# A change to a kernel

A Trainium2 kernel in raw Bass. Each change is traced through the code before it is run; then its result is given, and at the end why.

## The inputs

From the reference program:

~~~python
kernel_name = 'mk_vit_tower_cls_d1_tok_img1024_r4_459782'
~~~

The reference program's inputs, by name, type and shape:

~~~text
x: float32 [16, 96, 96, 3]
cls_tok: float32 [1, 1, 256]
L0_tok_W_proj: float32 [256, 768]
L0_tok_b_proj: float32 [256]
L0_tok_pos_emb: float32 [36, 256]
L0_attn_W_qkv: float32 [256, 768]
L0_attn_b_qkv: float32 [768]
L0_attn_W_out: float32 [256, 256]
L0_attn_b_out: float32 [256]
L0_ffn_w_red: float32 [256, 16]
L0_ffn_wg: float32 [8, 16]
L0_ffn_w1: float32 [8, 256, 1024]
L0_ffn_b1: float32 [8, 1024]
L0_ffn_w2: float32 [8, 1024, 256]
L0_ffn_b2: float32 [8, 256]
~~~

## The kernel

This version passes the check below.

~~~python
from contextlib import ExitStack
import numpy as np
import concourse.bass as bass
from concourse import mybir
ALU = mybir.AluOpType
ACT = mybir.ActivationFunctionType
F32 = mybir.dt.float32
BF16 = mybir.dt.bfloat16
U32 = mybir.dt.uint32
I32 = mybir.dt.int32
AX = mybir.AxisListType
B, PATCHES, D, HEADS, DH = 16, 36, 256, 16, 16
S = PATCHES + 1
T = B * S
P = 128
NT = -(-T // P)
TP = NT * P
TAIL = T - (NT - 1) * P
PD = 768
KE = PD // P
KD = D // P
HH = HEADS // KD
HS = HH * S
PAIRS = B // 2
UNITS = PAIRS * KD
ROW_B = 64
ROWS = ROW_B + S
GH = 3
CH = -(-HH // GH)
GS = GH * S
VW = DH + 1
VI = HEADS * VW
E, F = 8, 1024
FT = F // P
SLOTS = E * P
OVF = (T + E * (P - 1)) // P - E
RING = 4
EPS = 1e-5
FAR = 4096.0
NOROW = 1024
_F = {}
_at = 0
for _name, _n in (("ident", P), ("kmask", HH), ("vmask", 2 * HEADS), ("revidx", E), ("keyoff", NT),
                  ("valid", NT), ("thr", OVF), ("tri", E * E), ("tilenum", OVF), ("pow", 2),
                  ("iota", SLOTS)):
    _F[_name] = (_at, _at + _n)
    _at += _n
NF = _at
_B = {}
_at = 0
for _name, _n in (("ident", ROW_B), ("causal", HS), ("ones", P), ("before", P), ("token", 3 * NT)):
    _B[_name] = (_at, _at + _n)
    _at += _n
NB = _at
PROJ_AT = {2 * (-(-min(P * (j + 1), T) // (2 * S)) - 1) + 1 + 4: j for j in range(NT)}
STEPS = max(PROJ_AT) + 4
def constants():
    cf = np.zeros((P, NF), np.float32)
    p = np.arange(P)
    def put(name, v):
        a, b = _F[name]
        cf[:, a:b] = v
    put("ident", np.eye(P))
    put("kmask", p[:, None] // DH == np.arange(HH)[None])
    h = np.arange(2 * HEADS) % HH
    put("vmask", p[:, None] // S == (h % GH)[None])
    put("revidx", E - np.arange(E)[None])
    tok = p[:, None] + P * np.arange(NT)[None]
    put("keyoff", E * P + FAR * (tok >= T))
    put("valid", tok < T)
    put("thr", P * (1 + np.arange(OVF))[None])
    put("tri", (np.arange(E)[:, None] >= np.arange(E)[None]).reshape(1, -1))
    put("tilenum", np.arange(OVF)[None])
    put("pow", np.array([[-0.5, 0.5]]))
    put("iota", np.arange(SLOTS)[None])
    cb = np.zeros((P, NB), np.float32)
    def putb(name, v):
        a, b = _B[name]
        cb[:, a:b] = v
    putb("ident", np.eye(P)[:, :ROW_B])
    causal = np.where(np.arange(S)[None] <= p[:, None], 0.0, -1e30)
    putb("causal", np.tile(causal, (1, HH)))
    putb("ones", 1.0)
    putb("before", p[:, None] < p[None])
    putb("token", np.stack([tok // 8, tok % 8, np.ones_like(tok)], -1).reshape(P, -1))
    sel = np.zeros((S + 1, TP), np.float32)
    t = np.arange(T)
    sel[t % S, t] = 1.0
    sel[S, t] = t % S > 0
    return cf, cb.astype(np.dtype("bfloat16")), sel
def vit_tower(nc, embed_in, table, w_qkv, b_qk, b_v, w_out, b_out, wg, w_red_t, w1, b1, w2, b2,
              cf_d, cb_d, sel_d, out):
    ctx = ExitStack()
    with ctx:
        def sb(name, shape, dt=F32):
            return ctx.enter_context(nc.sbuf_tensor(name, shape, dt))
        def sem(name):
            return ctx.enter_context(nc.semaphore(name))
        hz_d = nc.dram_tensor("hz_scratch", [TP, 2 * D], F32, kind="Internal").ap()
        cf = sb("cf", [P, NF])
        cb = sb("cb", [P, NB], BF16)
        def C(name):
            a, b = _F[name]
            return cf[:, a:b]
        def CB(name):
            a, b = _B[name]
            return cb[:, a:b]
        ident = C("ident")
        sel = sb("sel", [S + 1, TP])
        tab = sb("tab", [S + 1, D])
        wqkv = sb("wqkv", [P, KD, 3 * D])
        wout = sb("wout", [P, KD, D])
        bqk = sb("bqk", [P, 2 * KD])
        bqs = sb("bqs", [P, KD])
        bv = sb("bv", [P, KD])
        bout = sb("bout", [P, D])
        b1s = sb("b1s", [P, E, FT])
        b1o = sb("b1o", [P, OVF, FT])
        b2s = sb("b2s", [P, E, D])
        b2o = sb("b2o", [P, OVF, D])
        wgs = sb("wgs", [E, 16])
        wgsq = sb("wgsq", [E, 16])
        wgn = sb("wgn", [E, 16])
        wgv = sb("wgv", [E, 4])
        wgnt = sb("wgnt", [16, E])
        wredt = sb("wredt", [16, D])
        G = sb("G", [P, KD, E])
        early = sb("early", [P, KE * (TP + D)])
        emb = early[:, :].rearrange("p (k n) -> p k n", k=KE)
        vbd = early[0:GS, 0:B * VI + VW]
        h = sb("h", [P, NT, D])
        xnt = sb("xnt", [P, KD, TP])
        qt = sb("qt", [P, KD, TP])
        kt = sb("kt", [P, KD, T])
        wide = sb("wide", [P, KD * B * HS])
        kbd = wide[:, :].rearrange("p (c b h s) -> p c b h s", c=KD, b=B, h=HH)
        place = wide[:, 0:NT * SLOTS // 2].bitcast(BF16).rearrange("p (j s) -> p j s", j=NT)
        shifted = sb("shifted", [ROWS, 2, HS])
        probs = sb("probs", [ROWS, 2, (HH + 1) * S])
        probst = sb("probst", [GS, 2, CH * ROWS])
        negmax = sb("negmax", [ROWS, 2, HH])
        rsum = sb("rsum", [ROWS, 2, HH])
        o = sb("o", [ROWS, 2, P])
        ot = sb("ot", [P, KD, TP])
        stats = sb("stats", [P, NT, 6])
        mv = sb("mv", [P, NT, 2])
        veps = sb("veps", [P, NT])
        rstd = sb("rstd", [P, NT])
        stats2 = sb("stats2", [P, NT, 6])
        mv2 = sb("mv2", [P, NT, 2])
        veps2 = sb("veps2", [P, NT])
        rstd2 = sb("rstd2", [P, NT])
        hz = sb("hz", [P, NT, 2 * D])
        xn = hz[:, :, D:2 * D]
        zt = sb("zt", [P, 2, KD, P])
        lg = sb("lg", [P, NT, E])
        lmax = sb("lmax", [P, NT])
        cand = sb("cand", [P, NT, E])
        prio = sb("prio", [P, NT, E])
        best = sb("best", [P, NT])
        hot = sb("hot", [P, NT, E])
        hotb = sb("hotb", [P, NT, E], BF16)
        low = sb("low", [P, NT, E])
        elow = sb("elow", [P, NT, E])
        esum = sb("esum", [P, NT])
        score = sb("score", [P, NT])
        rem = sb("rem", [P, 2, NT])
        info = sb("info", [P, NT, 6], BF16)
        rtmp = sb("rtmp", [P, NT, E])
        rank = sb("rank", [P, NT])
        kbase = sb("kbase", [P, NT])
        kover = sb("kover", [P, NT])
        ksum = sb("ksum", [P, NT])
        key = sb("key", [P, NT])
        NTILE = E + OVF
        inf = sb("inf", [P, NTILE, 6])
        rowf = sb("rowf", [P, NTILE])
        skip = sb("skip", [P, NTILE])
        growu = sb("growu", [P, NTILE], U32)
        srowu = sb("srowu", [P, NTILE], U32)
        sc2 = sb("sc2", [P, NTILE])
        slotscore = sb("slotscore", [P, NTILE])
        over = sb("over", [P, E, OVF])
        novf = sb("novf", [P, E])
        cnt = sb("cnt", [P, E])
        pre = sb("pre", [P, E, E])
        incl = sb("incl", [P, E])
        excl = sb("excl", [P, E])
        tcmp = sb("tcmp", [P, OVF, E])
        teid = sb("teid", [P, OVF + 1])
        meta = sb("meta", [P, OVF + 1], I32)
        tbase = sb("tbase", [P, NT])
        okey = sb("okey", [P, 3, NT])
        at = [0]
        def late(n):
            at[0] += n
            return early[:, at[0] - n:at[0]]
        rows = late(RING * 2 * D).rearrange("p (r n) -> p r n", r=RING)
        gt = late(2 * FT * P).rearrange("p (b f n) -> p b f n", b=2, f=FT)
        xt = late(2 * KD * P).rearrange("p (b k n) -> p b k n", b=2, k=KD)
        yout = late(2 * D).rearrange("p (b n) -> p b n", b=2)
        ysum = sb("ysum", [P, 2, D])
        w1s = sb("w1s", [P, RING, KD, F])
        w2s = sb("w2s", [P, RING, FT, D])
        thrice = [w[:, RING - 1, :, :].rearrange("p a b -> p (a b)")[:, 0:B * GS] for w in (w1s, w2s)]
        ps = ctx.enter_context(nc.psum_tensor("ps", [P, 8, 512], F32))
        BS, BP, BO, BV, BZ = 0, 2, 4, 6, 7
        cum = ps[:, 5, 64:64 + NT * E].rearrange("p (j e) -> p j e", e=E)
        cntp = ps[:, 5, 112:112 + E]
        lgp = [ps[:, bank, 320:320 + NT * E].rearrange("p (j e) -> p j e", e=E) for bank in (BZ, BV)]
        EARLY = 2
        infp = ps[:, 4, 128:128 + 6 * (E + OVF)].rearrange("p (t c) -> p t c", c=6)
        names = """loaded_sel loaded_tab loaded_cf loaded_cb loaded_wqkv loaded_wout loaded_bqk
            loaded_bv loaded_bout loaded_b1 loaded_b2 loaded_wg loaded_wred
            embedded h_saved veps_ready rstd_ready xn_ready xnt_ps xnt_ready thrice_ready
            wg_sq wg_norm wgn_ready wgnt_ps wgnt_ready g_ps g_ready bqs_ready
            qk_ps k_ready q_ready kbd_dve kbd_act v_zeroed v_ps v_ready pads_ready
            scores_ps shifted_ready probs_ready probst_ps probst_ready o_ps o_ready ot_ps ot_ready
            hb_ready proj_ps veps2_ready rstd2_ready h2_ready z_ready zt_ps zt_ready logits_ps
            hz_stored hot_ready low_ready elow_ready cum_ps info_ready place_ready info_ps slots_ready
            xt_ps xt_ready hidden_ps gelu_ready y_ps y_ready
            meta_ready oplace_ready oinfo_ps oslots_ready
            dve_chain""".split()
        q = {n: sem(n) for n in names}
        loaded_emb = [sem(f"loaded_emb{k}") for k in range(KE)]
        loaded_w = [sem(f"loaded_w{r}") for r in range(RING)]
        scattered = [sem(f"scattered{b}") for b in range(2)]
        gathered = [sem(f"gathered{r}") for r in range(RING)]
        block = ctx.enter_context(nc.Block())
        def used_columns(ap):
            return ap.rearrange("p (a s) -> p a s", a=2)[:, :, 0:S]
        def tile_of(t):
            b1t = b1s[:, t, :] if t < E else b1o[:, t - E, :]
            b2t = b2s[:, t, :] if t < E else b2o[:, t - E, :]
            return t % RING, b1t, b2t
        @block.sync
        def _(sp):
            for k in range(KE):
                sp.dma_start(emb[:, k, :], embed_in[k]).then_inc(loaded_emb[k], 16)
            sp.dma_start(wqkv[:, :, :], w_qkv.rearrange("(k p) n -> p k n", p=P)).then_inc(q["loaded_wqkv"], 16)
            sp.dma_start(wout[:, :, :], w_out.rearrange("(k p) n -> p k n", p=P)).then_inc(q["loaded_wout"], 16)
            def load_expert(t):
                r = t % RING
                if t >= RING:
                    sp.wait_ge(q["y_ps"], t - RING + 1)
                sp.dma_start(w1s[:, r, :, :], w1[t].rearrange("(k p) f -> p k f", p=P)).then_inc(loaded_w[r], 16)
                sp.dma_start(w2s[:, r, :, :], w2[t].rearrange("(k p) d -> p k d", p=P)).then_inc(loaded_w[r], 16)
            for t in range(RING - 1):
                load_expert(t)
            for j in range(NT):
                if j == 2:
                    sp.wait_ge(q["v_ps"], PAIRS)
                    load_expert(RING - 1)
                sp.wait_ge(q["z_ready"], j + 1)
                sp.dma_start(hz_d[j * P:(j + 1) * P, :], hz[:, j, :]).then_inc(q["hz_stored"], 16)
            for t in range(RING, E):
                load_expert(t)
            sp.wait_ge(q["meta_ready"], 1)
            n = sp.value_load(meta[0:1, OVF:OVF + 1], min_val=0, max_val=OVF)
            for i in range(OVF):
                with sp.If(n > i):
                    e = sp.value_load(meta[0:1, i:i + 1], min_val=0, max_val=E - 1)
                    r = (E + i) % RING
                    sp.wait_ge(q["y_ps"], E + i - RING + 1)
                    sp.dma_start(w1s[:, r, :, :],
                                 w1[bass.ds(e, 1)].rearrange("o (k p) f -> p (o k) f", p=P)).then_inc(loaded_w[r], 16)
                    sp.dma_start(w2s[:, r, :, :],
                                 w2[bass.ds(e, 1)].rearrange("o (k p) d -> p (o k) d", p=P)).then_inc(loaded_w[r], 16)
                    sp.dma_start(b1o[:, i, :],
                                 b1[bass.ds(e, 1)].rearrange("o p f -> p (o f)")).then_inc(loaded_w[r], 16)
                    sp.dma_start(b2o[:, i, :], b2[bass.ds(e, 1)].partition_broadcast(P).rearrange("p o d -> p (o d)"))\
                      .then_inc(loaded_w[r], 16)
            for b in range(2):
                sp.wait_ge(scattered[b], 16 * E // 2)
        @block.scalar
        def _(act):
            act.dma_start(sel[:, :], sel_d).then_inc(q["loaded_sel"], 16)
            act.dma_start(tab[:, :], table).then_inc(q["loaded_tab"], 16)
            act.dma_start(cf[:, :], cf_d).then_inc(q["loaded_cf"], 16)
            act.dma_start(wgs[:, :], wg).then_inc(q["loaded_wg"], 16)
            act.dma_start(wredt[:, :], w_red_t).then_inc(q["loaded_wred"], 16)
            act.dma_start(cb[:, :], cb_d).then_inc(q["loaded_cb"], 16)
            act.dma_start(bqk[:, :], b_qk).then_inc(q["loaded_bqk"], 16)
            act.dma_start(bv[:, :], b_v).then_inc(q["loaded_bv"], 16)
            act.dma_start(bout[:, :], b_out.partition_broadcast(P)).then_inc(q["loaded_bout"], 16)
            act.dma_start(b1s[:, :, :], b1.rearrange("e p f -> p e f")).then_inc(q["loaded_b1"], 16)
            act.dma_start(b2s[:, :, :], b2.partition_broadcast(P)).then_inc(q["loaded_b2"], 16)
            for j in range(NT):
                act.wait_ge(q["embedded"], j + 1)
                nc.scalar.activation(h[:, j, :], ps[:, j, 0:D], ACT.Copy).then_inc(q["h_saved"], 1)
            for j in range(NT):
                act.wait_ge(q["xnt_ps"], j + 1)
                nc.scalar.activation(xnt[:, :, j * P:(j + 1) * P],
                                     ps[:, 5 + j % 2, 0:KD * P].rearrange("p (k n) -> p k n", k=KD),
                                     ACT.Copy).then_inc(q["xnt_ready"], 1)
            act.wait_ge(q["xnt_ready"], NT)
            for k in range(KD):
                nc.scalar.activation(thrice[k].rearrange("p (b r s) -> p b r s", r=GH, s=S),
                                     xnt[:, k, 0:T].rearrange("p (b s) -> p b s", s=S).unsqueeze(2)
                                     .to_broadcast([P, B, GH, S]), ACT.Copy).then_inc(q["thrice_ready"], 1)
            act.wait_ge(q["bqs_ready"], 1)
            act.wait_ge(q["pads_ready"], 1)
            for c in range(KD):
                act.wait_ge(q["qk_ps"], KD + c + 1)
                nc.scalar.activation(qt[:, c, 0:T].rearrange("p (a n) -> p a n", a=2),
                                     ps[:, 2 + 2 * c:4 + 2 * c, 0:T // 2],
                                     ACT.Identity, bias=bqs[:, c:c + 1], scale=DH ** -0.5).then_inc(q["q_ready"], 1)
            act.wait_ge(q["k_ready"], 2)
            act.wait_ge(q["loaded_cf"], 16)
            for hd in range(5, HH):
                nc.scalar.activation(kbd[:, 1, :, hd, :], kt[:, 1, :].rearrange("p (b s) -> p b s", s=S), ACT.Copy,
                                     scale=C("kmask")[:, hd:hd + 1]).then_inc(q["kbd_act"], 1)
            act.wait_ge(q["loaded_bv"], 16)
            zj = 0
            for i in range(STEPS):
                if i < UNITS:
                    act.wait_ge(q["shifted_ready"], i + 1)
                    if i >= 2:
                        act.wait_ge(q["probst_ps"], i - 1)
                    nc.scalar.activation(probs[:, i % 2, 0:HS], shifted[:, i % 2, :], ACT.Exp).then_inc(q["probs_ready"], 1)
                if 0 <= i - 1 < UNITS:
                    u = i - 1
                    act.wait_ge(q["probst_ps"], u + 1)
                    if u >= 2:
                        act.wait_ge(q["o_ps"], u - 1)
                    nc.scalar.activation(probst[:, u % 2, :], ps[0:GS, BP + u % 2, 0:CH * ROWS], ACT.Copy)\
                        .then_inc(q["probst_ready"], 1)
                if 0 <= i - 3 < UNITS:
                    u = i - 3
                    pair, c = u // 2, u % 2
                    act.wait_ge(q["ot_ps"], u + 1)
                    src = used_columns(ps[:, BO + u % 2, 320:320 + 2 * ROW_B])
                    nc.scalar.activation(ot[:, c, pair * 2 * S:(pair + 1) * 2 * S].rearrange("p (a s) -> p a s", a=2),
                                         src, ACT.Identity, bias=bv[:, c:c + 1]).then_inc(q["ot_ready"], 1)
                if i - 2 in PROJ_AT:
                    j = PROJ_AT[i - 2]
                    act.wait_ge(q["zt_ps"], j + 1)
                    if j >= 2:
                        act.wait_ge(q["logits_ps"], j - 1)
                    nc.scalar.activation(zt[:, j % 2, :, :],
                                         ps[:, BZ, 0:KD * P].rearrange("p (k n) -> p k n", k=KD),
                                         ACT.Copy).then_inc(q["zt_ready"], 1)
            act.wait_ge(q["low_ready"], 1)
            nc.scalar.activation(elow[:, :, :], low[:, :, :], ACT.Exp).then_inc(q["elow_ready"], 1)
            act.wait_ge(q["loaded_b1"], 16)
            def gelu(t):
                b1t = tile_of(t)[1]
                if t >= 2:
                    act.wait_ge(q["y_ps"], t - 1)
                for f in range(FT):
                    if f % 4 == 0:
                        act.wait_ge(q["hidden_ps"], 2 * t + f // 4 + 1)
                    nc.scalar.activation(gt[:, t % 2, f, :],
                                         ps[:, 2 * (t % 2) + f // 4, (f % 4) * P:(f % 4 + 1) * P],
                                         ACT.Gelu, bias=b1t[:, f:f + 1]).then_inc(q["gelu_ready"], 1)
            for t in range(E):
                gelu(t)
            act.wait_ge(q["meta_ready"], 1)
            n = act.value_load(meta[0:1, OVF:OVF + 1], min_val=0, max_val=OVF)
            for i in range(OVF):
                with act.If(n > i):
                    act.wait_ge(loaded_w[i % RING], 32 * 2 + 64)
                    gelu(E + i)
        @block.tensor
        def _(pe):
            pe.wait_ge(q["loaded_sel"], 16)
            pe.wait_ge(q["loaded_tab"], 16)
            for j in range(NT):
                nc.tensor.matmul(ps[:, j, 0:D], sel[:, j * P:(j + 1) * P], tab[:, :], start=True, stop=False)
            for k in range(KE):
                pe.wait_ge(loaded_emb[k], 16)
                for j in range(NT):
                    m = nc.tensor.matmul(ps[:, j, 0:D], emb[:, k, j * P:(j + 1) * P], emb[:, k, TP:TP + D],
                                         start=False, stop=(k == KE - 1))
                    if k == KE - 1:
                        m.then_inc(q["embedded"], 1)
            pe.wait_ge(q["wgn_ready"], 1)
            nc.tensor.transpose(ps[0:16, BZ, 0:E], wgn[:, :], ident[0:E, 0:E]).then_inc(q["wgnt_ps"], 1)
            pe.wait_ge(q["wgnt_ready"], 1)
            pe.wait_ge(q["loaded_wred"], 16)
            for k in range(KD):
                m = nc.tensor.matmul(ps[:, BZ, 16 + k * E:16 + (k + 1) * E], wredt[:, k * P:(k + 1) * P], wgnt[:, :],
                                     start=True, stop=True)
            m.then_inc(q["g_ps"], 1)
            for j in range(NT):
                pe.wait_ge(q["xn_ready"], j + 1)
                if j >= 2:
                    pe.wait_ge(q["xnt_ready"], j - 1)
                for k in range(KD):
                    m = nc.tensor.transpose(ps[:, 5 + j % 2, k * P:(k + 1) * P], xn[:, j, k * P:(k + 1) * P], ident)
                m.then_inc(q["xnt_ps"], 1)
            pe.wait_ge(q["loaded_wqkv"], 16)
            pe.wait_ge(q["xnt_ready"], NT)
            pe.wait_ge(q["h_saved"], NT)
            pe.wait_ge(q["g_ready"], 1)
            for m_, (col, bank) in enumerate(((D, 0), (D + P, 6), (0, 2), (P, 4))):
                for a in range(2):
                    for k in range(KD):
                        m = nc.tensor.matmul(ps[:, bank + a, 0:T // 2], wqkv[:, k, col:col + P],
                                             xnt[:, k, a * T // 2:(a + 1) * T // 2], start=(k == 0), stop=(k == KD - 1))
                m.then_inc(q["qk_ps"], 1)
            def values(pair):
                if pair >= 1:
                    pe.wait_ge(q["v_ready"], pair)
                else:
                    pe.wait_ge(q["k_ready"], 2)
                    pe.wait_ge(q["thrice_ready"], KD)
                for a in range(2):
                    t0 = (2 * pair + a) * GS
                    for k in range(KD):
                        lhs = thrice[k][:, t0:t0 + GS]
                        m = nc.tensor.matmul(ps[0:GS, BV, a * D:(a + 1) * D], lhs, wqkv[:, k, 2 * D:3 * D],
                                             start=(k == 0), stop=(k == KD - 1))
                m.then_inc(q["v_ps"], 1)
            def scores(u):
                pair, c = u // 2, u % 2
                bank = BS + u % 2
                if u < 2:
                    pe.wait_ge(q["q_ready"], u + 1)
                    pe.wait_ge(q["kbd_dve"], (HH, HH + 5)[u])
                    if u:
                        pe.wait_ge(q["kbd_act"], HH - 5)
                else:
                    pe.wait_ge(q["shifted_ready"], u - 1)
                for a, w in ((0, ROW_B), (1, S)):
                    t0 = (2 * pair + a) * S
                    nc.tensor.matmul(ps[a * ROW_B:a * ROW_B + w, bank, 0:HS], qt[:, c, t0:t0 + w],
                                     kbd[:, c, 2 * pair + a, :, :].rearrange("p h s -> p (h s)"), start=True, stop=False)
                for a, w in ((0, ROW_B), (1, S)):
                    m = nc.tensor.matmul(ps[a * ROW_B:a * ROW_B + w, bank, 0:HS], CB("ident")[0:S, 0:w],
                                         CB("causal")[0:S, :], start=False, stop=True)
                m.then_inc(q["scores_ps"], 1)
            def transposed(u):
                pe.wait_ge(q["probs_ready"], u + 1)
                if u >= 2:
                    pe.wait_ge(q["probst_ready"], u - 1)
                for g in range(CH):
                    m = nc.tensor.transpose(ps[0:GS, BP + u % 2, g * ROWS:(g + 1) * ROWS],
                                            probs[:, u % 2, g * GS:(g + 1) * GS], ident[0:ROWS, 0:ROWS])
                m.then_inc(q["probst_ps"], 1)
            def attend(u):
                pair, c = u // 2, u % 2
                pe.wait_ge(q["probst_ready"], u + 1)
                pe.wait_ge(q["v_ready"], pair + 1)
                if u >= 2:
                    pe.wait_ge(q["ot_ready"], u - 1)
                for g in range(CH):
                    col = 2 * pair * VI + (c * HH + g * GH) * VW
                    rhs = early[0:GS, col:col + 2 * VI].rearrange("p (a n) -> p a n", a=2)[:, :, 0:GH * VW]
                    dst = ps[0:ROWS, BO + u % 2, 0:2 * CH * GH * VW].rearrange("p (a n) -> p a n", a=2)
                    m = nc.tensor.matmul(dst[:, :, g * GH * VW:(g + 1) * GH * VW],
                                         probst[:, u % 2, g * ROWS:(g + 1) * ROWS], rhs, start=True, stop=True)
                m.then_inc(q["o_ps"], 1)
            def turned(u):
                pe.wait_ge(q["o_ready"], u + 1)
                nc.tensor.transpose(ps[:, BO + u % 2, 320:320 + ROWS], o[:, u % 2, :], ident[0:ROWS, 0:ROWS])\
                    .then_inc(q["ot_ps"], 1)
            pe.wait_ge(q["loaded_cb"], 16)
            pe.wait_ge(q["pads_ready"], 1)
            values(0)
            for i in range(STEPS):
                if i < UNITS:
                    scores(i)
                    if i % 2 == 0 and i // 2 + 1 < PAIRS:
                        values(i // 2 + 1)
                if 0 <= i - 1 < UNITS:
                    transposed(i - 1)
                if 0 <= i - 2 < UNITS:
                    attend(i - 2)
                if 0 <= i - 3 < UNITS:
                    turned(i - 3)
                if i - 3 in PROJ_AT:
                    j = PROJ_AT[i - 3]
                    pe.wait_ge(q["zt_ready"], j + 1)
                    if j == EARLY:
                        pe.wait_ge(q["v_ready"], PAIRS)
                    for k in range(KD):
                        m = nc.tensor.matmul(lgp[j >= EARLY][:, j, :], zt[:, j % 2, k, :], G[:, k, :],
                                             start=(k == 0), stop=(k == KD - 1))
                    m.then_inc(q["logits_ps"], 1)
                if i - 2 in PROJ_AT:
                    j = PROJ_AT[i - 2]
                    pe.wait_ge(q["z_ready"], j + 1)
                    for k in range(KD):
                        m = nc.tensor.transpose(ps[:, BZ, k * P:(k + 1) * P],
                                                hz[:, j, D + k * P:D + (k + 1) * P], ident)
                    m.then_inc(q["zt_ps"], 1)
                if i in PROJ_AT:
                    j = PROJ_AT[i]
                    if j == 0:
                        pe.wait_ge(q["loaded_wout"], 16)
                    else:
                        pe.wait_ge(q["zt_ready"], j)
                    pe.wait_ge(q["ot_ready"], i - 3)
                    for k in range(KD):
                        m = nc.tensor.matmul(ps[:, BZ, 0:D], ot[:, k, j * P:(j + 1) * P], wout[:, k, :],
                                             start=(k == 0), stop=(k == KD - 1))
                    m.then_inc(q["proj_ps"], 1)
            pe.wait_ge(q["hot_ready"], 1)
            hot_flat = hotb[:, :, :].rearrange("p j e -> p (j e)")
            nc.tensor.matmul(cum.rearrange("p j e -> p (j e)"), CB("before"), hot_flat, start=True, stop=False)
            for i in range(NT - 1):
                m = nc.tensor.matmul(cum[:, i + 1:NT, :], CB("ones"),
                                     hotb[:, i, :].unsqueeze(1).to_broadcast([P, NT - 1 - i, E]),
                                     start=False, stop=(i == NT - 2))
            for j in range(NT):
                m = nc.tensor.matmul(cntp, CB("ones"), hotb[:, j, :], start=(j == 0), stop=(j == NT - 1))
            m.then_inc(q["cum_ps"], 1)
            def slot_info(t, c):
                for j in range(NT):
                    m = nc.tensor.matmul(infp[:, t, :], place[:, j, c:c + P], info[:, j, :],
                                         start=(j == 0), stop=(j == NT - 1))
                return m
            pe.wait_ge(q["info_ready"], 1)
            for part, (t0, t1) in enumerate(((0, 2), (2, E))):
                pe.wait_ge(q["place_ready"], part + 1)
                for t in range(t0, t1):
                    m = slot_info(t, t * P)
                m.then_inc(q["info_ps"], 1)
            def turn_rows(t):
                pe.wait_ge(gathered[t % RING], 16 * (t // RING + 1))
                if t >= 2:
                    pe.wait_ge(q["xt_ready"], t - 1)
                for k in range(KD):
                    m = nc.tensor.transpose(ps[:, 6 + t % 2, k * P:(k + 1) * P],
                                            rows[:, t % RING, D + k * P:D + (k + 1) * P], ident)
                m.then_inc(q["xt_ps"], 1)
            def hidden(t):
                r = t % RING
                pe.wait_ge(loaded_w[r], 32 * (t // RING + 1) + (32 if t >= E else 0))
                pe.wait_ge(q["xt_ready"], t + 1)
                if t >= 2:
                    pe.wait_ge(q["gelu_ready"], FT * (t - 1))
                for f in range(FT):
                    for k in range(KD):
                        m = nc.tensor.matmul(ps[:, 2 * (t % 2) + f // 4, (f % 4) * P:(f % 4 + 1) * P],
                                             w1s[:, r, k, f * P:(f + 1) * P], xt[:, t % 2, k, :],
                                             start=(k == 0), stop=(k == KD - 1))
                    if f % 4 == 3:
                        m.then_inc(q["hidden_ps"], 1)
            def down(t):
                r = t % RING
                if t >= 2:
                    pe.wait_ge(q["y_ready"], t - 1)
                for f in range(FT):
                    pe.wait_ge(q["gelu_ready"], FT * t + f + 1)
                    m = nc.tensor.matmul(ps[:, 4 + t % 2, 0:D], gt[:, t % 2, f, :], w2s[:, r, f, :],
                                         start=(f == 0), stop=(f == FT - 1))
                m.then_inc(q["y_ps"], 1)
            turn_rows(0)
            hidden(0)
            for t in range(1, E):
                turn_rows(t)
                hidden(t)
                down(t - 1)
            down(E - 1)
            pe.wait_ge(q["meta_ready"], 1)
            n = pe.value_load(meta[0:1, OVF:OVF + 1], min_val=0, max_val=OVF)
            with pe.If(n > 0):
                pe.wait_ge(q["oplace_ready"], 1)
                pe.wait_ge(q["y_ready"], E - 1)
                for i in range(OVF):
                    m = slot_info(E + i, i * P)
                m.then_inc(q["oinfo_ps"], 1)
            for i in range(OVF):
                with pe.If(n > i):
                    turn_rows(E + i)
                    hidden(E + i)
                    down(E + i)
        @block.vector
        def _(dve):
            chain = [0]
            def link(ins):
                chain[0] += 1
                ins.then_inc(q["dve_chain"], 1)
                dve.wait_ge(q["dve_chain"], chain[0])
            V = nc.vector
            dve.wait_ge(q["loaded_wg"], 16)
            link(V.tensor_tensor(wgsq[:, :], wgs[:, :], wgs[:, :], ALU.mult))
            V.tensor_reduce(wgv[:, 0:1], wgsq[:, :], AX.X, ALU.add).then_inc(q["wg_sq"], 1)
            dve.wait_ge(q["wg_norm"], 1)
            link(V.tensor_scalar(wgv[:, 2:3], wgv[:, 1:2], 1e-4, None, ALU.max))
            link(V.reciprocal(wgv[:, 3:4], wgv[:, 2:3]))
            V.tensor_scalar(wgn[:, :], wgs[:, :], wgv[:, 3:4], None, ALU.mult).then_inc(q["wgn_ready"], 1)
            dve.wait_ge(q["loaded_bqk"], 16)
            V.tensor_scalar(bqs[:, :], bqk[:, 0:KD], DH ** -0.5, None, ALU.mult).then_inc(q["bqs_ready"], 1)
            def norm_stats(src, st, m, ve, j, signal):
                link(V.bn_stats(st[:, j, :], src))
                link(V.bn_aggr(m[:, j, :], st[:, j, :]))
                V.tensor_scalar(ve[:, j:j + 1], m[:, j, 1:2], EPS, None, ALU.add).then_inc(signal, 1)
            def norm_apply(dst, src, m, rs, j):
                return V.tensor_scalar(dst, src, m[:, j, 0:1], rs[:, j:j + 1], ALU.subtract, ALU.mult)
            for j in range(NT + 1):
                if j < NT:
                    dve.wait_ge(q["h_saved"], j + 1)
                    norm_stats(h[:, j, :], stats, mv, veps, j, q["veps_ready"])
                if j:
                    dve.wait_ge(q["rstd_ready"], j)
                    norm_apply(xn[:, j - 1, :], h[:, j - 1, :], mv, rstd, j - 1).then_inc(q["xn_ready"], 1)
            dve.wait_ge(q["wgnt_ps"], 1)
            V.tensor_copy(wgnt[:, :], ps[0:16, BZ, 0:E]).then_inc(q["wgnt_ready"], 1)
            dve.wait_ge(q["g_ps"], 1)
            V.tensor_copy(G[:, :, :], ps[:, BZ, 16:16 + KD * E].rearrange("p (k e) -> p k e", e=E))\
                .then_inc(q["g_ready"], 1)
            for c in range(KD):
                dve.wait_ge(q["qk_ps"], c + 1)
                V.tensor_scalar(kt[:, c, :].rearrange("p (a n) -> p a n", a=2), ps[:, 6 * c:6 * c + 2, 0:T // 2],
                                bqk[:, KD + c:KD + c + 1], None, ALU.add).then_inc(q["k_ready"], 1)
                dve.wait_ge(q["k_ready"], c + 1)
                for hd in range(HH if c == 0 else 5):
                    V.tensor_scalar(kbd[:, c, :, hd, :], kt[:, c, :].rearrange("p (b s) -> p b s", s=S),
                                    C("kmask")[:, hd:hd + 1], None, ALU.mult).then_inc(q["kbd_dve"], 1)
            def values(pair):
                if pair == 0:
                    dve.wait_ge(q["v_zeroed"], 2)
                dve.wait_ge(q["v_ps"], pair + 1)
                V.tensor_tensor(
                    vbd[:, 2 * pair * VI:2 * (pair + 1) * VI].rearrange("p (h w) -> p h w", w=VW)[:, :, 0:DH],
                    ps[0:GS, BV, :].rearrange("p (h w) -> p h w", w=DH),
                    C("vmask")[0:GS, :].unsqueeze(2).to_broadcast([GS, 2 * HEADS, DH]), ALU.mult).then_inc(q["v_ready"], 1)
            values(0)
            for i in range(STEPS):
                if i < UNITS:
                    s3 = ps[0:ROWS, BS + i % 2, 0:HS].rearrange("p (h s) -> p h s", s=S)
                    dve.wait_ge(q["scores_ps"], i + 1)
                    link(V.tensor_reduce(negmax[:, i % 2, :], s3, AX.X, ALU.max, negate=True))
                    if i >= 2:
                        dve.wait_ge(q["probs_ready"], i - 1)
                    V.tensor_tensor(shifted[:, i % 2, :].rearrange("p (h s) -> p h s", s=S), s3,
                                    negmax[:, i % 2, :].unsqueeze(2).to_broadcast([ROWS, HH, S]), ALU.add)\
                        .then_inc(q["shifted_ready"], 1)
                    if i % 2 == 0 and i // 2 + 1 < PAIRS:
                        values(i // 2 + 1)
                if 0 <= i - 2 < UNITS:
                    u = i - 2
                    o4 = ps[0:ROWS, BO + u % 2, 0:2 * CH * GH * VW].rearrange("p (a h w) -> p a h w", a=2, w=VW)
                    dve.wait_ge(q["o_ps"], u + 1)
                    link(V.reciprocal(rsum[:, u % 2, :], o4[:, 0, 0:HH, DH:VW].rearrange("p h w -> p (h w)")))
                    if u >= 2:
                        dve.wait_ge(q["ot_ps"], u - 1)
                    for a, (r0, r1) in enumerate(((0, ROW_B), (ROW_B, ROWS))):
                        m = V.tensor_tensor(o[r0:r1, u % 2, :].rearrange("p (h w) -> p h w", w=DH),
                                            o4[r0:r1, a, 0:HH, 0:DH],
                                            rsum[r0:r1, u % 2, :].unsqueeze(2).to_broadcast([r1 - r0, HH, DH]), ALU.mult)
                        if a == 0:
                            link(m)
                    m.then_inc(q["o_ready"], 1)
                if i in PROJ_AT:
                    j = PROJ_AT[i]
                    dve.wait_ge(q["proj_ps"], j + 1)
                    dve.wait_ge(q["hb_ready"], j + 1)
                    V.tensor_tensor(hz[:, j, 0:D], ps[:, BZ, 0:D], h[:, j, :], ALU.add).then_inc(q["h2_ready"], 1)
                    dve.wait_ge(q["h2_ready"], j + 1)
                    norm_stats(hz[:, j, 0:D], stats2, mv2, veps2, j, q["veps2_ready"])
                if i - 1 in PROJ_AT:
                    j = PROJ_AT[i - 1]
                    dve.wait_ge(q["rstd2_ready"], j + 1)
                    norm_apply(hz[:, j, D:2 * D], hz[:, j, 0:D], mv2, rstd2, j).then_inc(q["z_ready"], 1)
            over_e = lambda ap: ap.unsqueeze(2).to_broadcast([P, NT, E])
            over_j = lambda ap: ap.unsqueeze(1).to_broadcast([P, NT, E])
            dve.wait_ge(q["logits_ps"], NT)
            V.tensor_copy(lg[:, 0:EARLY, :], lgp[0][:, 0:EARLY, :])
            link(V.tensor_copy(lg[:, EARLY:NT, :], lgp[1][:, EARLY:NT, :]))
            link(V.tensor_reduce(lmax[:, :], lg[:, :, :], AX.X, ALU.max))
            link(V.tensor_tensor(cand[:, :, :], lg[:, :, :], over_e(lmax[:, :]), ALU.is_equal))
            link(V.tensor_tensor(prio[:, :, :], cand[:, :, :], over_j(C("revidx")), ALU.mult))
            link(V.tensor_reduce(best[:, :], prio[:, :, :], AX.X, ALU.max))
            link(V.tensor_tensor(cand[:, :, :], over_j(C("revidx")), over_e(best[:, :]), ALU.is_equal))
            V.tensor_tensor(hotb[:, :, :], cand[:, :, :], over_e(C("valid")), ALU.mult).then_inc(q["hot_ready"], 1)
            V.tensor_tensor(hot[:, :, :], cand[:, :, :], over_e(C("valid")), ALU.mult)
            link(V.tensor_tensor(low[:, :, :], lg[:, :, :], over_e(lmax[:, :]), ALU.subtract))
            V.scalar_tensor_tensor(kbase[:, :], best[:, :], -float(P), C("keyoff"), ALU.mult, ALU.add)\
                .then_inc(q["low_ready"], 1)
            dve.wait_ge(q["cum_ps"], 1)
            V.tensor_copy(cnt[:, :], cntp)
            link(V.tensor_tensor(rtmp[:, :, :], cum, hot[:, :, :], ALU.mult))
            link(V.tensor_reduce(rank[:, :], rtmp[:, :, :], AX.X, ALU.add))
            V.tensor_scalar(kover[:, :], rank[:, :], float(P), FAR, ALU.is_ge, ALU.mult)
            link(V.tensor_tensor(ksum[:, :], rank[:, :], kbase[:, :], ALU.add))
            link(V.tensor_tensor(key[:, :], ksum[:, :], kover[:, :], ALU.add))
            def places(c0, c1):
                for j in range(NT):
                    m = V.tensor_scalar(place[:, j, c0:c1], C("iota")[:, c0:c1], key[:, j:j + 1], None, ALU.is_equal)
                m.then_inc(q["place_ready"], 1)
            places(0, 2 * P)
            dve.wait_ge(q["elow_ready"], 1)
            link(V.tensor_reduce(esum[:, :], elow[:, :, :], AX.X, ALU.add))
            link(V.reciprocal(score[:, :], esum[:, :]))
            V.tensor_copy(info[:, :, 0:3], CB("token").rearrange("p (j c) -> p j c", c=3))
            link(V.tensor_copy(info[:, :, 3], score[:, :]))
            link(V.tensor_tensor(rem[:, 0, :], score[:, :], info[:, :, 3], ALU.subtract))
            link(V.tensor_copy(info[:, :, 4], rem[:, 0, :]))
            link(V.tensor_tensor(rem[:, 1, :], rem[:, 0, :], info[:, :, 4], ALU.subtract))
            V.tensor_copy(info[:, :, 5], rem[:, 1, :]).then_inc(q["info_ready"], 1)
            def slots(t0, t1, signal):
                link(V.tensor_copy(inf[:, t0:t1, :], infp[:, t0:t1, :]))
                V.scalar_tensor_tensor(rowf[:, t0:t1], inf[:, t0:t1, 0], 8.0, inf[:, t0:t1, 1], ALU.mult, ALU.add)
                V.tensor_scalar(skip[:, t0:t1], inf[:, t0:t1, 2], -float(NOROW), float(NOROW), ALU.mult, ALU.add)
                link(V.tensor_tensor(sc2[:, t0:t1], inf[:, t0:t1, 3], inf[:, t0:t1, 4], ALU.add))
                V.tensor_tensor(slotscore[:, t0:t1], sc2[:, t0:t1], inf[:, t0:t1, 5], ALU.add)
                link(V.tensor_tensor(srowu[:, t0:t1], rowf[:, t0:t1], skip[:, t0:t1], ALU.add))
                V.tensor_copy(growu[:, t0:t1], rowf[:, t0:t1]).then_inc(signal, 1)
            dve.wait_ge(q["info_ps"], 1)
            slots(0, 2, q["slots_ready"])
            places(2 * P, SLOTS)
            dve.wait_ge(q["info_ps"], 2)
            slots(2, E, q["slots_ready"])
            def overflow():
                link(V.tensor_tensor(over[:, :, :], cnt[:, :].unsqueeze(2).to_broadcast([P, E, OVF]),
                                     C("thr").unsqueeze(1).to_broadcast([P, E, OVF]), ALU.is_gt))
                link(V.tensor_reduce(novf[:, :], over[:, :, :], AX.X, ALU.add))
                link(V.tensor_tensor(pre[:, :, :], C("tri").rearrange("p (a b) -> p a b", b=E),
                                     novf[:, :].unsqueeze(1).to_broadcast([P, E, E]), ALU.mult))
                link(V.tensor_reduce(incl[:, :], pre[:, :, :], AX.X, ALU.add))
                V.tensor_tensor(excl[:, :], incl[:, :], novf[:, :], ALU.subtract)
                link(V.tensor_tensor(tcmp[:, :, :], incl[:, :].unsqueeze(1).to_broadcast([P, OVF, E]),
                                     C("tilenum").unsqueeze(2).to_broadcast([P, OVF, E]), ALU.is_le))
                link(V.tensor_reduce(teid[:, 0:OVF], tcmp[:, :, :], AX.X, ALU.add))
                V.tensor_scalar(meta[:, 0:OVF], teid[:, 0:OVF], float(E - 1), None, ALU.min)
                link(V.tensor_copy(meta[:, OVF:OVF + 1], incl[:, E - 1:E]))
                link(V.tensor_tensor(rtmp[:, :, :], hot[:, :, :], over_j(excl[:, :]), ALU.mult))
                V.tensor_scalar(okey[:, 0, :], rank[:, :], float(P), -FAR, ALU.is_ge, ALU.mult)
                link(V.tensor_reduce(tbase[:, :], rtmp[:, :, :], AX.X, ALU.add))
                link(V.scalar_tensor_tensor(okey[:, 1, :], tbase[:, :], float(P), rank[:, :], ALU.mult, ALU.add))
                V.scalar_tensor_tensor(okey[:, 2, :], okey[:, 1, :], FAR - P, okey[:, 0, :], ALU.add, ALU.add)\
                    .then_inc(q["meta_ready"], 1)
            def rows_turned(t):
                dve.wait_ge(q["xt_ps"], t + 1)
                if t >= 2:
                    dve.wait_ge(q["hidden_ps"], 2 * (t - 1))
                V.tensor_copy(xt[:, t % 2, :, :],
                              ps[:, 6 + t % 2, 0:D].rearrange("p (k n) -> p k n", k=KD))\
                    .then_inc(q["xt_ready"], 1)
            def result(t):
                b2t = tile_of(t)[2]
                dve.wait_ge(q["y_ps"], t + 1)
                c = V.tensor_tensor(ysum[:, t % 2, :], ps[:, 4 + t % 2, 0:D], b2t, ALU.add)
                link(c)
                if t >= 2:
                    dve.wait_ge(scattered[t % 2], 16 * (t // 2))
                V.scalar_tensor_tensor(yout[:, t % 2, :], ysum[:, t % 2, :], slotscore[:, t:t + 1],
                                       rows[:, t % RING, 0:D], ALU.mult, ALU.add).then_inc(q["y_ready"], 1)
            dve.wait_ge(q["loaded_b2"], 16)
            rows_turned(0)
            for t in range(1, E):
                rows_turned(t)
                if t == 1:
                    overflow()
                result(t - 1)
            result(E - 1)
            dve.wait_ge(q["meta_ready"], 1)
            n = dve.value_load(meta[0:1, OVF:OVF + 1], min_val=0, max_val=OVF)
            with dve.If(n > 0):
                for j in range(NT):
                    m = V.tensor_scalar(place[:, j, 0:OVF * P], C("iota")[:, 0:OVF * P], okey[:, 2, j:j + 1], None,
                                        ALU.is_equal)
                m.then_inc(q["oplace_ready"], 1)
                dve.wait_ge(q["oinfo_ps"], 1)
                slots(E, E + OVF, q["oslots_ready"])
            for i in range(OVF):
                with dve.If(n > i):
                    rows_turned(E + i)
                    result(E + i)
        @block.gpsimd
        def _(pool):
            pool.memset(qt[:, :, T:TP], 0.0)
            pool.memset(ot[:, :, T:TP], 0.0)
            pool.memset(probs[:, :, HS:(HH + 1) * S], 0.0).then_inc(q["pads_ready"], 1)
            pool.wait_ge(q["loaded_cf"], 16)
            pool.wait_ge(q["wg_sq"], 1)
            pool.tensor_tensor(wgv[:, 1:2], wgv[:, 0:1], C("pow")[0:E, 1:2], ALU.pow).then_inc(q["wg_norm"], 1)
            for j in range(NT):
                pool.wait_ge(q["veps_ready"], j + 1)
                pool.tensor_tensor(rstd[:, j:j + 1], veps[:, j:j + 1], C("pow")[:, 0:1], ALU.pow)\
                    .then_inc(q["rstd_ready"], 1)
            pool.memset(vbd, 0.0).then_inc(q["v_zeroed"], 1)
            pool.wait_ge(q["v_zeroed"], 1)
            pool.tensor_copy(
                vbd[:, 0:B * VI].rearrange("p (a h w) -> p a h w", a=B // 2, w=VW)[:, :, :, DH],
                C("vmask")[0:GS, :].unsqueeze(1).to_broadcast([GS, B // 2, 2 * HEADS])).then_inc(q["v_zeroed"], 1)
            pool.wait_ge(q["loaded_bout"], 16)
            for j in range(NT):
                pool.wait_ge(q["xn_ready"], j + 1)
                pool.tensor_tensor(h[:, j, :], h[:, j, :], bout[:, :], ALU.add).then_inc(q["hb_ready"], 1)
            for j in range(NT):
                pool.wait_ge(q["veps2_ready"], j + 1)
                pool.tensor_tensor(rstd2[:, j:j + 1], veps2[:, j:j + 1], C("pow")[:, 0:1], ALU.pow)\
                    .then_inc(q["rstd2_ready"], 1)
            def gather(t):
                pool.indirect_dma_start(rows[:, t % RING, :], None, hz_d,
                                        bass.IndirectOffsetOnAxis(growu[:, t:t + 1], 0)).then_inc(gathered[t % RING], 16)
            def scatter(t):
                pool.wait_ge(q["y_ready"], t + 1)
                pool.indirect_dma_start(out, bass.IndirectOffsetOnAxis(srowu[:, t:t + 1], 0), yout[:, t % 2, :], None,
                                        bounds_check=T - 1, oob_is_err=False).then_inc(scattered[t % 2], 16)
            pool.wait_ge(q["hz_stored"], 16 * NT)
            for t in range(RING):
                pool.wait_ge(q["slots_ready"], 1 if t < 2 else 2)
                gather(t)
            for t in range(E):
                scatter(t)
                if t + RING < E:
                    gather(t + RING)
            pool.wait_ge(q["meta_ready"], 1)
            n = pool.value_load(meta[0:1, OVF:OVF + 1], min_val=0, max_val=OVF)
            with pool.If(n > 0):
                pool.wait_ge(q["oslots_ready"], 1)
                pool.nop()
            for i in range(OVF):
                with pool.If(n > i):
                    gather(E + i)
                    scatter(E + i)
                    pool.wait_ge(scattered[i % 2], 16 * ((E + i) // 2 + 1))
_OUT = ((B, S, D), "float32")
def kernel(**inputs):
    import concourse.bacc as _bacc
    from concourse.bass_utils import run_bass_kernel_spmd as _run
    a = {n: np.ascontiguousarray(v) for n, v in inputs.items()}
    x = a["x"].reshape(B, 6, 16, 6, 16, 3).transpose(2, 4, 5, 0, 1, 3).reshape(PD, B, PATCHES)
    emb = np.zeros((PD, TP + D), np.float32)
    emb[:, :T].reshape(PD, B, S)[:, :, 1:] = x
    emb[:, TP:] = a["L0_tok_W_proj"].T
    table = np.concatenate([a["cls_tok"].reshape(1, D), a["L0_tok_pos_emb"], a["L0_tok_b_proj"].reshape(1, D)])
    bqkv = a["L0_attn_b_qkv"].reshape(3 * KD, P)
    cf, cb, sel = constants()
    arrays = {
        "embed_in": emb.reshape(KE, P, TP + D),
        "table": table,
        "w_qkv": a["L0_attn_W_qkv"],
        "b_qk": bqkv[0:2 * KD].T,
        "b_v": bqkv[2 * KD:].T,
        "w_out": a["L0_attn_W_out"],
        "b_out": a["L0_attn_b_out"],
        "wg": a["L0_ffn_wg"],
        "w_red_t": a["L0_ffn_w_red"].T,
        "w1": a["L0_ffn_w1"],
        "b1": a["L0_ffn_b1"].reshape(E, FT, P).transpose(0, 2, 1),
        "w2": a["L0_ffn_w2"],
        "b2": a["L0_ffn_b2"],
        "const_f32": cf,
        "const_bf16": cb,
        "const_sel": sel,
    }
    arrays = {n: np.ascontiguousarray(v) for n, v in arrays.items()}
    nc = _bacc.Bacc("TRN2", target_bir_lowering=False, num_devices=1)
    args = [nc.dram_tensor(n, v.shape, mybir.dt.from_np(v.dtype), kind="ExternalInput").ap() for n, v in arrays.items()]
    out = nc.dram_tensor("out", [T, D], F32, kind="ExternalOutput").ap()
    vit_tower(nc, *args, out)
    r = _run(nc, [arrays], core_ids=[0])
    return r.results[0]["out"].reshape(_OUT[0])
~~~

## The check

Each version is built for the chip and then run in the instruction-level simulator with its race detector on. The run must end, and the outputs must be finite and agree with the reference within bounds. A version can fail by a data race, a semaphore race, a deadlock, NaN or inf, wrong values, a read of memory that it has not written, or a refusal by the build. The simulator fills memory that was never written with NaN and refuses most reads of bytes that still belong to an earlier tile.

## Change 1, to the kernel above

~~~diff
--- before.py
+++ after.py
@@ -291,7 +291,7 @@
             for j in range(NT):
                 act.wait_ge(q["xnt_ps"], j + 1)
                 nc.scalar.activation(xnt[:, :, j * P:(j + 1) * P],
-                                     ps[:, 5 + j % 2, 0:KD * P].rearrange("p (k n) -> p k n", k=KD),
+                                     ps[:, 5 + 2 * (j % 2), 0:KD * P].rearrange("p (k n) -> p k n", k=KD),
                                      ACT.Copy).then_inc(q["xnt_ready"], 1)
             act.wait_ge(q["xnt_ready"], NT)
             for k in range(KD):
@@ -367,13 +367,19 @@
             pe.wait_ge(q["loaded_tab"], 16)
             for j in range(NT):
                 nc.tensor.matmul(ps[:, j, 0:D], sel[:, j * P:(j + 1) * P], tab[:, :], start=True, stop=False)
-            for k in range(KE):
+            def embed(k, j):
+                return nc.tensor.matmul(ps[:, j, 0:D], emb[:, k, j * P:(j + 1) * P], emb[:, k, TP:TP + D],
+                                        start=False, stop=(k == KE - 1))
+            for k in range(KE - 3):
                 pe.wait_ge(loaded_emb[k], 16)
                 for j in range(NT):
-                    m = nc.tensor.matmul(ps[:, j, 0:D], emb[:, k, j * P:(j + 1) * P], emb[:, k, TP:TP + D],
-                                         start=False, stop=(k == KE - 1))
-                    if k == KE - 1:
-                        m.then_inc(q["embedded"], 1)
+                    embed(k, j)
+            for k in range(KE - 3, KE):
+                pe.wait_ge(loaded_emb[k], 16)
+            for j in range(NT):
+                for k in range(KE - 3, KE):
+                    m = embed(k, j)
+                m.then_inc(q["embedded"], 1)
             pe.wait_ge(q["wgn_ready"], 1)
             nc.tensor.transpose(ps[0:16, BZ, 0:E], wgn[:, :], ident[0:E, 0:E]).then_inc(q["wgnt_ps"], 1)
             pe.wait_ge(q["wgnt_ready"], 1)
@@ -382,23 +388,31 @@
                 m = nc.tensor.matmul(ps[:, BZ, 16 + k * E:16 + (k + 1) * E], wredt[:, k * P:(k + 1) * P], wgnt[:, :],
                                      start=True, stop=True)
             m.then_inc(q["g_ps"], 1)
-            for j in range(NT):
+            def turn_normalised(j):
                 pe.wait_ge(q["xn_ready"], j + 1)
                 if j >= 2:
                     pe.wait_ge(q["xnt_ready"], j - 1)
                 for k in range(KD):
-                    m = nc.tensor.transpose(ps[:, 5 + j % 2, k * P:(k + 1) * P], xn[:, j, k * P:(k + 1) * P], ident)
+                    m = nc.tensor.transpose(ps[:, 5 + 2 * (j % 2), k * P:(k + 1) * P], xn[:, j, k * P:(k + 1) * P], ident)
                 m.then_inc(q["xnt_ps"], 1)
+            HALF = T // 2
+            for j in range(-(-HALF // P)):
+                turn_normalised(j)
             pe.wait_ge(q["loaded_wqkv"], 16)
-            pe.wait_ge(q["xnt_ready"], NT)
             pe.wait_ge(q["h_saved"], NT)
             pe.wait_ge(q["g_ready"], 1)
-            for m_, (col, bank) in enumerate(((D, 0), (D + P, 6), (0, 2), (P, 4))):
-                for a in range(2):
+            pe.wait_ge(q["xnt_ready"], -(-HALF // P))
+            for a in range(2):
+                for n, (col, bank) in enumerate(((D, 0), (D + P, 6), (0, 2), (P, 4))):
                     for k in range(KD):
-                        m = nc.tensor.matmul(ps[:, bank + a, 0:T // 2], wqkv[:, k, col:col + P],
-                                             xnt[:, k, a * T // 2:(a + 1) * T // 2], start=(k == 0), stop=(k == KD - 1))
-                m.then_inc(q["qk_ps"], 1)
+                        m = nc.tensor.matmul(ps[:, bank + a, 0:HALF], wqkv[:, k, col:col + P],
+                                             xnt[:, k, a * HALF:(a + 1) * HALF], start=(k == 0), stop=(k == KD - 1))
+                    if a:
+                        m.then_inc(q["qk_ps"], 1)
+                if a == 0:
+                    for j in range(-(-HALF // P), NT):
+                        turn_normalised(j)
+                    pe.wait_ge(q["xnt_ready"], NT)
             def values(pair):
                 if pair >= 1:
                     pe.wait_ge(q["v_ready"], pair)
@@ -549,9 +563,11 @@
                 m.then_inc(q["y_ps"], 1)
             turn_rows(0)
             hidden(0)
+            turn_rows(1)
             for t in range(1, E):
-                turn_rows(t)
                 hidden(t)
+                if t + 1 < E:
+                    turn_rows(t + 1)
                 down(t - 1)
             down(E - 1)
             pe.wait_ge(q["meta_ready"], 1)
@@ -742,10 +758,11 @@
                                        rows[:, t % RING, 0:D], ALU.mult, ALU.add).then_inc(q["y_ready"], 1)
             dve.wait_ge(q["loaded_b2"], 16)
             rows_turned(0)
+            rows_turned(1)
+            overflow()
             for t in range(1, E):
-                rows_turned(t)
-                if t == 1:
-                    overflow()
+                if t + 1 < E:
+                    rows_turned(t + 1)
                 result(t - 1)
             result(E - 1)
             dve.wait_ge(q["meta_ready"], 1)
~~~

### Trace

1. The diff in order.
   - ACT `xnt` copy: source bank `5 + j % 2` becomes `5 + 2 * (j % 2)`, banks 5,7,5,7,5.
   - PE embedding: for k = 3..5, all three waits come first, then the loop is j outer, k inner; `embedded` is incremented on k = 5.
   - PE `turn_normalised(j)`: the transposes go to bank 5 or 7. j = 0..2 now come before the waits on `loaded_wqkv`, `h_saved` and `g_ready`; j = 3,4 come between the halves of the QK matmuls.
   - QK loop: `a` is outer, and `qk_ps` is incremented only when a = 1.
   - Expert loop: `turn_rows(t+1)` moves ahead of `down(t-1)`. On DVE, `rows_turned(1)` and `overflow()` precede the loop.

2. Sizes. T = 16*37 = 592, NT = 5, TP = 640, HALF = 296, and ceil(296/128) = 3. The a = 0 half reads `xnt` columns 0:296, inside tiles 0..2 (0:384). `pe.wait_ge(q["xnt_ready"], -(-HALF // P))` waits for 3, so those columns are written before they are read. The a = 1 half reads 296:592 after `xnt_ready` reaches 5.

3. Embedding. Each of banks 0..4 gets its start matmul from `sel`, then k = 0,1,2, then k = 3,4,5. Per bank it is still one group of seven, with stop on k = 5. Every `loaded_emb[k]` has a wait ahead of its first use. `embedded` rises 1..5 in j order, and ACT reads bank j after j+1. TensorE matmuls complete in program order, so bank j is finished at that count. ACT reading bank 0 while PE writes bank 1 touches different banks. This closes.

4. Bank 7 is `BZ`. Who else uses it at this stage? PE writes `ps[0:16, BZ, 0:E]` (wgnt) and `ps[:, BZ, 16 + k * E:16 + (k + 1) * E]`, which is columns 16:32 for k = 0,1, then increments `g_ps`. DVE reads both: `V.tensor_copy(wgnt...)` with `wgnt_ready`, then `dve.wait_ge(q["g_ps"], 1)` and `V.tensor_copy(G[:, :, :], ps[:, BZ, 16:16 + KD * E]...)` with `g_ready`.

5. Does anything hold the transpose for j = 1 until that G copy is done? PE's order after the G matmuls is:
   - `turn_normalised(0)`: waits `xn_ready >= 1`, writes bank 5 columns 0:256.
   - `turn_normalised(1)`: waits `xn_ready >= 2`. `if j >= 2` is false, so there is no `xnt_ready` wait. It writes bank 7 columns 0:256.
   - `turn_normalised(2)`: waits `xn_ready >= 3` and `xnt_ready >= 1`.
   - Only then `pe.wait_ge(q["g_ready"], 1)`.

   The bank 7 write covers columns 16:32, the bytes the G copy reads.

6. Could `xn_ready` imply the G copy? DVE emits all five `norm_apply` increments first, then waits `wgnt_ps`, then copies `wgnt`, then waits `g_ps`, then copies G. So `xn_ready` says nothing about G. PE itself waited on `wgnt_ready`, which DVE signals after its norm loop; at that moment `xn_ready` is already 5. Hence the waits in `turn_normalised(0)` and `turn_normalised(1)` pass at once. PE issues four transposes right behind the G matmuls while DVE is only waking on `g_ps`. The overlap is likely as well as permitted.

7. Nor can ACT close it: its `xnt_ready` increments depend on `xnt_ps` alone, and PE does not wait on ACT before j = 1. There is thus a write after read with no ordering between PE's j = 1 transposes and DVE's G copy. It is also a same-bank access by two engines; the Trainium skill's PSUM page says a TensorE write meeting a VectorE read in one bank and quadrant raises `PSUM_COLLISION`. Before the change, the j = 1 transposes used bank 6, and bank 7 was next written by the QK matmuls behind the `g_ready` wait.

8. Other uses of banks 5 and 7. j = 2 to bank 5 waits `xnt_ready >= 1`, j = 3 to bank 7 waits 2, j = 4 to bank 5 waits 3. Each is the copy of the previous tile in that bank. QK a = 0 writes banks 0,6,2,4; bank 6 is now untouched by transposes, and banks 0..4 are behind `h_saved >= 5`. QK a = 1 writes 1,7,3,5 after `xnt_ready >= 5`, so ACT's reads of 5 and 7 are finished.

9. `qk_ps` now counts on the a = 1 group in order K0, K1, Q0, Q1. DVE at count 1 reads banks 0,1: a = 0 finished long before and a = 1 bank 1 is complete. Count 2 gives banks 6,7; counts 3 and 4 give 2,3 and 4,5. The four increments match the waits `c + 1` and `KD + c + 1`. Does DVE reading banks 0,1 collide with PE? PE is then on 7,3,5. No.

10. Is there a deadlock in the first half? `turn_normalised(3)` needs `xnt_ready >= 2`, which ACT supplies from its own loop with no dependence on QK. None.

11. Expert loop. PE order: turn 0, hidden 0, turn 1, hidden 1, turn 2, down 0, hidden 2, turn 3, down 1. DVE: rows 0, rows 1, overflow, rows 2, result 0, rows 3, result 1. `rows_turned(2)` needs `xt_ps >= 3` and `hidden_ps >= 2`, both before `down(0)`. `turn_rows(4)`, after `hidden(3)`, needs `gather(4)`, which follows `scatter(0)` and `y_ready >= 1`; `down(0)` is already past, as is result 0. At t = 6: `turn_rows(7)` precedes `down(5)`, needs `scatter(3)`, hence `down(3)`, already issued. No cycle appears.

12. Buffers there: `turn_rows(t)` waits `xt_ready >= t-1`, freeing bank 6 or 7 from t-2. `rows_turned(t)` waits `hidden_ps >= 2(t-1)`, freeing `xt[t%2]` from hidden(t-2). The `rows` slot is regathered only after scatter(t), which follows result(t). `down(0)` into bank 4 follows `hidden(1)`, which waits `xt_ready >= 2`, given by DVE after its `slots` reads of bank 4. All are ordered.

13. Weighing. One fault stands: `turn_normalised(1)` writes bank 7 columns 0:256 with no wait on `g_ready`, while DVE copies G from columns 16:32. The missing order holds on every schedule, and the timing puts the accesses close together early in the run. A corrupted G would also misroute tokens, but the race detector should object first. The forecast is a data race on PSUM bank 7.

Verdict before the run: it fails with a data race (chance of passing: 4 in 100).

### Result

The version failed with a data race.

~~~text
PsumBankConflict: PSUM bank conflict (core 0): DVE READ(ps) and the earlier PE WRITE(ps) both use PSUM bank 7, partitions 0-31, and nothing orders them: the earlier instruction is PE instruction #42 and engine DVE is only synchronized with PE instructions through #38.
Prior Instruction I-626 :  PE Matmult out=[dt.float32@ps_set+3712:[[4096, 128], [1, 128]]] in=[dt.float32@cf_set:[[1284, 128], [1, 128]], dt.float32@hz_set+896:[[2560, 128], [1, 128]]] start_tensor_calc=True stop_tensor_calc=True is_transpose=True tile_size=(128, 128) tile_position=(0, 0)  update:S[xnt_ps]++1
Current Instruction I-1677 : DVE TensorCopy wait:S[g_ps]>=1 out=[dt.float32@G_set:[[16, 128], [1, 16]]] in=[dt.float32@ps_set+3600:[[4096, 128], [1, 16]]]  update:S[g_ready]++1
~~~

## Trying a fix

Step 5 found this fault. PE I-626 writes at +3712, which is 7 * 512 + 128: the k = 1 transpose of j = 1 in bank 7. DVE I-1677 is the G copy at +3600, column 16. DVE is synchronized only through PE #38; the write is #42. A repair needs `g_ready` awaited before that tile.

~~~diff
--- before.py
+++ after.py
@@ -397,9 +397,9 @@
                 m.then_inc(q["xnt_ps"], 1)
             HALF = T // 2
+            pe.wait_ge(q["g_ready"], 1)
             for j in range(-(-HALF // P)):
                 turn_normalised(j)
             pe.wait_ge(q["loaded_wqkv"], 16)
             pe.wait_ge(q["h_saved"], NT)
-            pe.wait_ge(q["g_ready"], 1)
             pe.wait_ge(q["xnt_ready"], -(-HALF // P))
             for a in range(2):
~~~

The G copy now finishes before any transpose reaches bank 7, and the earlier `wgnt` copy finishes with it. The moved wait cannot deadlock: DVE needs only `wgnt_ps` and `g_ps`, both issued earlier by PE, and its norm loop needs nothing later from PE. No count changes. The j = 3 transpose and the a = 1 matmuls keep their `xnt_ready` waits. The remaining risk is a hidden fault in the reordered expert loop, where recounting finds every buffer guarded. Chance of passing: 93 in 100.

The patched version passed the check.

The pass confirms that the earlier `g_ready` wait removes the conflict, and that no second fault showed in the check; the patched version was not run on a chip. "before any transpose reaches bank 7" is too wide: the `wgn` transpose writes there before the G copy. The patch cures the fault. It gives up the overlap of j = 0 in bank 5 with the G copy; a wait just before `turn_normalised(1)` would keep it.

## Why change 1 failed

The deciding rule, in the message and the Trainium skill's PSUM page, is order per bank and quadrant, so disjoint columns do not excuse the named pair. In the kernel before the change, j = 1 used bank 6, and bank 7 was next written behind the `g_ready` wait. On a chip (not run), overlap would raise `PSUM_COLLISION` and can corrupt G.

The trace in hindsight. The forecast was right. Steps 5 and 6 decided it: `turn_normalised(1)` has no `xnt_ready` wait, `g_ready` is awaited only after j = 2, and `xn_ready` is complete before the G copy. Step 5 argued from columns 16:32, which the k = 0 transpose overwrites; the message names the k = 1 transpose, and step 7 covered that with the same-bank rule. Counted from 1, PE #38 is the last G matmul (5 + 30 + 1 + 2 = 38), and #39 to #42 are the four transposes of step 6, two for j = 0 and two for j = 1. The pass of the patched version supports steps 8 to 12, since it keeps the QK split, the new banks and the expert order.

To carry over. When a change moves a PSUM write to another bank, or moves it ahead of a wait, list, by name and alias, every access by another engine to the same bank and 32-partition quadrant that may still be pending. Find the wait or chain of waits that orders the new write against each, even where the columns are disjoint.
